# First full version of the fused LayerNorm, Mamba-style scan and gated FFN kernel, hand-synchronised over five engines in a four-trip batch loop

A Trainium2 kernel in raw Bass, reviewed for correctness before it was run.

## The reference

~~~python
import numpy as np
import jax
import jax.numpy as jnp
def _softmax(x, axis=-1):
    return jax.nn.softmax(x, axis=axis)
def _gelu(x):
    return jax.nn.gelu(x, approximate=True)
def _silu(x):
    return jax.nn.silu(x)
def _sigmoid(x):
    return jax.nn.sigmoid(x)
def _layernorm(x, axis=-1, eps=1e-05):
    m = jnp.mean(x, axis=axis, keepdims=True)
    v = jnp.var(x, axis=axis, keepdims=True)
    return (x - m) / jnp.sqrt(v + eps)
def _scatter_add(tgt, idx, src, axis=0):
    return tgt.at[idx].add(src)
def _segment_sum(src, seg, n):
    return jax.ops.segment_sum(src, seg, n)
kernel_name = 'mk_recurrent_d1_jaxref_r8_84aeb4'
def setup_inputs(seed: int=0):
    np.random.seed(seed)
    _w = jnp.asarray
    def _L0_attn_setup():
        import jax, jax.numpy as jnp
        import numpy as np
        H = 512
        D = 1024
        N = 16
        K = 4
        R = 32
        BATCH = 1
        L = 256
        EPS = 1e-06
        def _rmsnorm(x, w):
            return x * jax.lax.rsqrt(jnp.mean(x * x, axis=-1, keepdims=True) + EPS) * w
        key = jax.random.key(seed)
        ks = jax.random.split(key, 10)
        s = 0.02
        return {'hidden_states': jax.random.normal(ks[0], (BATCH, L, H), jnp.float32), 'W_in': jax.random.normal(ks[1], (2 * D, H), jnp.float32) * s, 'conv_w': jax.random.normal(ks[2], (D, K), jnp.float32) * s, 'conv_b': jax.random.normal(ks[3], (D,), jnp.float32) * s, 'Wx': jax.random.normal(ks[4], (R + 2 * N, D), jnp.float32) * s, 'dt_ln_w': jnp.ones((R,), jnp.float32), 'b_ln_w': jnp.ones((N,), jnp.float32), 'c_ln_w': jnp.ones((N,), jnp.float32), 'Wdt': jax.random.normal(ks[5], (D, R), jnp.float32) * s, 'dt_bias': jax.random.normal(ks[6], (D,), jnp.float32) * s, 'A': -jnp.exp(jax.random.normal(ks[7], (D, N), jnp.float32) * 0.5), 'D_param': jnp.ones((D,), jnp.float32), 'W_out': jax.random.normal(ks[8], (H, D), jnp.float32) * s}
    _L0_attn_in = _L0_attn_setup()
    def _L0_ffn_setup():
        import jax, jax.numpy as jnp
        import numpy as np
        HIDDEN = 512
        INTER = 1376
        key = jax.random.key(seed)
        k0, k1, k2, k3 = jax.random.split(key, 4)
        scale_h = 1.0 / np.sqrt(HIDDEN)
        scale_i = 1.0 / np.sqrt(INTER)
        return {'x': jax.random.normal(k0, (4, 32, HIDDEN), dtype=jnp.float32), 'w_gate': jax.random.normal(k1, (INTER, HIDDEN), dtype=jnp.float32) * scale_h, 'w_up': jax.random.normal(k2, (INTER, HIDDEN), dtype=jnp.float32) * scale_h, 'w_down': jax.random.normal(k3, (HIDDEN, INTER), dtype=jnp.float32) * scale_i}
    _L0_ffn_in = _L0_ffn_setup()
    _d = {'L0_attn_hidden_states': _L0_attn_in['hidden_states'], 'L0_attn_W_in': _L0_attn_in['W_in'], 'L0_attn_conv_w': _L0_attn_in['conv_w'], 'L0_attn_conv_b': _L0_attn_in['conv_b'], 'L0_attn_Wx': _L0_attn_in['Wx'], 'L0_attn_dt_ln_w': _L0_attn_in['dt_ln_w'], 'L0_attn_b_ln_w': _L0_attn_in['b_ln_w'], 'L0_attn_c_ln_w': _L0_attn_in['c_ln_w'], 'L0_attn_Wdt': _L0_attn_in['Wdt'], 'L0_attn_dt_bias': _L0_attn_in['dt_bias'], 'L0_attn_A': _L0_attn_in['A'], 'L0_attn_D_param': _L0_attn_in['D_param'], 'L0_attn_W_out': _L0_attn_in['W_out'], 'L0_ffn_w_gate': _L0_ffn_in['w_gate'], 'L0_ffn_w_up': _L0_ffn_in['w_up'], 'L0_ffn_w_down': _L0_ffn_in['w_down']}
    _x0 = _d['L0_attn_hidden_states']
    _d['L0_attn_hidden_states'] = jax.random.normal(jax.random.fold_in(jax.random.key(seed), 1), (4, 512, 512), dtype=_x0.dtype)
    del _x0
    return _d
def reference(L0_attn_hidden_states, L0_attn_W_in, L0_attn_conv_w, L0_attn_conv_b, L0_attn_Wx, L0_attn_dt_ln_w, L0_attn_b_ln_w, L0_attn_c_ln_w, L0_attn_Wdt, L0_attn_dt_bias, L0_attn_A, L0_attn_D_param, L0_attn_W_out, L0_ffn_w_gate, L0_ffn_w_up, L0_ffn_w_down):
    def _L0_attn_ref(hidden_states, W_in, conv_w, conv_b, Wx, dt_ln_w, b_ln_w, c_ln_w, Wdt, dt_bias, A, D_param, W_out):
        import jax, jax.numpy as jnp
        import numpy as np
        H = 512
        D = 1024
        N = 16
        K = 4
        R = 32
        BATCH = 1
        L = 256
        EPS = 1e-06
        def _rmsnorm(x, w):
            return x * jax.lax.rsqrt(jnp.mean(x * x, axis=-1, keepdims=True) + EPS) * w
        proj = hidden_states @ W_in.T
        u, gate = jnp.split(proj, 2, axis=-1)
        x = jnp.transpose(u, (0, 2, 1))
        x = jax.lax.conv_general_dilated(x, conv_w[:, None, :], window_strides=(1,), padding=[(K - 1, 0)], dimension_numbers=('NCH', 'OIH', 'NCH'), feature_group_count=D)
        u = jax.nn.silu(jnp.transpose(x, (0, 2, 1)) + conv_b)
        ssm_p = u @ Wx.T
        dt, Bm, Cm = jnp.split(ssm_p, [R, R + N], axis=-1)
        dt = _rmsnorm(dt, dt_ln_w)
        Bm = _rmsnorm(Bm, b_ln_w)
        Cm = _rmsnorm(Cm, c_ln_w)
        delta = jax.nn.softplus(dt @ Wdt.T + dt_bias)
        def step(state, xs):
            d_t, B_t, C_t, u_t = xs
            dA = jnp.exp(d_t[..., None] * A)
            state = dA * state + (d_t * u_t)[..., None] * B_t[:, None, :]
            y_t = jnp.einsum('bdn,bn->bd', state, C_t)
            return (state, y_t)
        init = jnp.zeros((hidden_states.shape[0], D, N), hidden_states.dtype)
        xs = (jnp.swapaxes(delta, 0, 1), jnp.swapaxes(Bm, 0, 1), jnp.swapaxes(Cm, 0, 1), jnp.swapaxes(u, 0, 1))
        _, ys = jax.lax.scan(step, init, xs)
        y = jnp.swapaxes(ys, 0, 1) + u * D_param
        y = y * jax.nn.silu(gate)
        return y @ W_out.T
    def _L0_ffn_ref(x, w_gate, w_up, w_down):
        import jax, jax.numpy as jnp
        import numpy as np
        HIDDEN = 512
        INTER = 1376
        gate = jax.nn.silu(jnp.einsum('bsh,ih->bsi', x, w_gate))
        up = jnp.einsum('bsh,ih->bsi', x, w_up)
        return jnp.einsum('bsi,hi->bsh', gate * up, w_down)
    x = L0_attn_hidden_states
    xn = _layernorm(x, axis=-1)
    s = _L0_attn_ref(xn, L0_attn_W_in, L0_attn_conv_w, L0_attn_conv_b, L0_attn_Wx, L0_attn_dt_ln_w, L0_attn_b_ln_w, L0_attn_c_ln_w, L0_attn_Wdt, L0_attn_dt_bias, L0_attn_A, L0_attn_D_param, L0_attn_W_out)
    g = _silu(_L0_ffn_ref(xn, L0_ffn_w_gate, L0_ffn_w_up, L0_ffn_w_down))
    x = x + s * g
    return x
_drawn_inputs = setup_inputs
def setup_inputs(seed=0):
    import zlib
    import numpy as np
    out = dict(_drawn_inputs(seed))
    spreads = {'L0_attn_dt_ln_w': (1.0, 0.2),
     'L0_attn_b_ln_w': (1.0, 0.2),
     'L0_attn_c_ln_w': (1.0, 0.2),
     'L0_attn_D_param': (1.0, 0.2)}
    factors = {}
    for name, (base, spread) in spreads.items():
        noise = np.random.default_rng([zlib.crc32(name.encode()), seed]).standard_normal(out[name].shape)
        drawn = base * np.exp(spread * noise) if base else spread * noise
        out[name] = jnp.asarray(drawn.astype(out[name].dtype))
    for name, factor in factors.items():
        out[name] = (out[name] * factor).astype(out[name].dtype)
    return out
~~~

## The kernel

A first version; none has passed the check yet.

The kernel computes the whole block in fp32, one batch per trip of a `Fori` loop on each engine. It runs LayerNorm, the input projection with a causal convolution and SiLU, the RMS-normed SSM parameters, and softplus. It then runs the selective scan as 32 units, with the FFN matmuls slotted between them on TensorE, and ends with gating, the output projection and the residual. ScalarE makes `dA`, GpSimd makes `dBu` and VectorE scans, over rings of three slots. The large buffer `S` is shared by the input tile, the scratch tiles, the FFN activations, the residual and the output tiles to fit SBUF.

~~~python
import numpy as np
import concourse.bass as bass
from concourse import mybir
from concourse.alu_op_type import AluOpType as ALU
from contextlib import ExitStack
NB, T, H, D, N, R, KC, I = 4, 512, 512, 1024, 16, 32, 4, 1376
P = 128
KH, KD, KI, TC = H // P, D // P, -(-I // P), T // P
HF = 2
JH = KD // HF
JQ = 2
QH = JH // JQ
UNITS = N * HF
F = R + 2 * N
LN_EPS, RMS_EPS = 1e-5, 1e-6
WD_RING, B_RING, S_RING = 3, 4, 3
def build(nc, x, w_in, w_out, w_x, w_dt, conv_w, conv_b, dt_b, a_par, d_par, ln_w, w_gu, w_dn, ident_d, out):
    fp32 = mybir.dt.float32
    ACT = mybir.ActivationFunctionType
    AX = mybir.AxisListType
    ctx = ExitStack()
    with ctx:
        def sb(name, shape):
            return ctx.enter_context(nc.sbuf_tensor("sb_" + name, shape, fp32))
        def sem(name):
            return ctx.enter_context(nc.semaphore(name))
        wout = sb("wout", [P, KD, H])
        wx = sb("wx", [P, KD, F])
        wdt = sb("wdt", [R, D])
        cw = sb("cw", [P, KD, KC])
        cb = sb("cb", [P, KD])
        dtb = sb("dtb", [P, KD])
        apar = sb("apar", [P, KD, N])
        dpar = sb("dpar", [P, KD])
        lnw = sb("lnw", [P, F])
        ident = sb("ident", [P, P])
        half = sb("half", [P, 3 * TC])
        win = sb("win", [P, KH, D])
        wgu = sb("wgu", [P, 2, 2, KH, P])
        wdn = sb("wdn", [P, WD_RING, H])
        xnT = sb("xnT", [P, KH, T])
        u = sb("u", [P, KD, T])
        delta = sb("delta", [P, KD, T])
        v = sb("v", [P, KD, T])
        ssm = sb("ssm", [P, TC, F])
        nrm = sb("nrm", [P, TC, F])
        dtB = sb("dtB", [R + N, T])
        bb = sb("bb", [P, B_RING, T])
        dA = sb("dA", [P, S_RING, JQ, T])
        dBu = sb("dBu", [P, S_RING, JQ, T])
        h = sb("h", [P, 2, JH, T])
        yT = sb("yT", [P, TC, D])
        gffn = sb("gffn", [P, TC, H])
        S = sb("S", [P, KI, T])
        stats = sb("stats", [P, TC, 6])
        mv = sb("mv", [P, TC, 2])
        rstd = sb("rstd", [P, 2, TC])
        ms = sb("ms", [P, 3, TC, 3])
        xt = S[:, 0:TC, :]
        acc_r = [S[:, 4 + r, :] for r in range(2)]
        tmp_r = [S[:, 6 + r, :] for r in range(2)]
        sg_r = [S[:, r, :] for r in range(2)]
        xres = S[:, 4:4 + TC, :]
        o_r = [S[:, 8 + r, :] for r in range(2)]
        pj = [ctx.enter_context(nc.psum_tensor(f"pj{i}", [P, T], fp32)) for i in range(4)]
        hT = [ctx.enter_context(nc.psum_tensor(f"hT{i}", [P, T], fp32)) for i in range(TC)]
        b_dram = nc.dram_tensor("b_rows", [N, T], fp32, kind="Internal").ap()
        const_in = sem("const_in")
        init_done = sem("init_done")
        x_in = sem("x_in")
        win_in = sem("win_in")
        ln_stat = sem("ln_stat")
        ln_aggr = sem("ln_aggr")
        ln_var = sem("ln_var")
        ln_rstd = sem("ln_rstd")
        xn_done = sem("xn_done")
        xT_ps = sem("xT_ps")
        xT_done = sem("xT_done")
        u_ps = sem("u_ps")
        tap0_done = sem("tap0_done")
        tap_done = sem("tap_done")
        ue_done = sem("ue_done")
        ur_done = sem("ur_done")
        u_done = sem("u_done")
        ssm_ps = sem("ssm_ps")
        sq_done = sem("sq_done")
        ms_done = sem("ms_done")
        mse_done = sem("mse_done")
        rms_done = sem("rms_done")
        nm_done = sem("nm_done")
        nrm_done = sem("nrm_done")
        dtT_ps = sem("dtT_ps")
        dtT_done = sem("dtT_done")
        b_out = sem("b_out")
        b_in = [sem(f"b_in{r}") for r in range(B_RING)]
        z_ps = sem("z_ps")
        sp_done = sem("sp_done")
        lin_done = sem("lin_done")
        del_done = sem("del_done")
        v_done = sem("v_done")
        dA_done = sem("dA_done")
        dBu_done = sem("dBu_done")
        scan_done = sem("scan_done")
        hT_ps = sem("hT_ps")
        y_done = sem("y_done")
        wgu_in = [sem(f"wgu_in{r}") for r in range(2)]
        wdn_in = [sem(f"wdn_in{r}") for r in range(WD_RING)]
        fg_ps = sem("fg_ps")
        fu_ps = sem("fu_ps")
        fe_done = sem("fe_done")
        fr_done = sem("fr_done")
        fs_done = sem("fs_done")
        f_done = sem("f_done")
        dn_used = sem("dn_used")
        ge_done = sem("ge_done")
        gr_done = sem("gr_done")
        g_done = sem("g_done")
        gt_ps = sem("gt_ps")
        yb_ps = sem("yb_ps")
        gte_done = sem("gte_done")
        gtr_done = sem("gtr_done")
        sg_done = sem("sg_done")
        yu_done = sem("yu_done")
        yg_done = sem("yg_done")
        o_ps = sem("o_ps")
        og_done = sem("og_done")
        o_done = sem("o_done")
        xr_in = sem("xr_in")
        out_dma = sem("out_dma")
        consts = [(wout, w_out), (wx, w_x), (wdt, w_dt), (cw, conv_w), (cb, conv_b), (dtb, dt_b),
                  (apar, a_par), (dpar, d_par), (ident, ident_d)]
        N_CONST = 16 * (len(consts) + 1)
        def ffn_slots(i):
            first_down = 2 * KI
            if i < first_down:
                return i // 2, i % 2, []
            share = [first_down + (t * (UNITS - first_down)) // KI for t in range(KI)]
            return None, None, [t for t in range(KI) if share[t] == i]
        block = ctx.enter_context(nc.Block())
        @block.sync
        def _(sp):
            for dst, src in consts:
                sp.dma_start(dst[:], src).then_inc(const_in, 16)
            sp.dma_start(lnw[:, :], ln_w.partition_broadcast(P)).then_inc(const_in, 16)
            with sp.Fori(0, NB) as b:
                sp.wait_ge(yg_done, b * KD)
                sp.wait_ge(sg_done, b * KD)
                sp.dma_start(xt, x[bass.ds(b, 1), :, :].rearrange("o (c p) h -> p (o c) h", p=P)).then_inc(x_in, 16)
                sp.dma_start(win[:, :, :], w_in[0]).then_inc(win_in, 16)
                sp.wait_ge(dn_used, b * KI)
                for t in range(2):
                    sp.dma_start(wgu[:, t % 2], w_gu[t]).then_inc(wgu_in[t % 2], 16)
                for t in range(WD_RING):
                    sp.dma_start(wdn[:, t, :], w_dn[t]).then_inc(wdn_in[t], 16)
                sp.wait_ge(dtT_done, b + 1)
                sp.dma_start(b_dram, dtB[R:R + N, :]).then_inc(b_out, 16)
                sp.wait_ge(b_out, (b + 1) * 16)
                for n in range(B_RING):
                    sp.dma_start(bb[:, n, :], b_dram[n, :].partition_broadcast(P)).then_inc(b_in[n], 16)
                sp.wait_ge(u_ps, (b + 1) * KD)
                sp.dma_start(win[:, :, :], w_in[1]).then_inc(win_in, 16)
                for n in range(N):
                    if n + B_RING < N:
                        sp.wait_ge(dBu_done, b * UNITS * QH + (n + 1) * HF * QH)
                        m = n + B_RING
                        sp.dma_start(bb[:, m % B_RING, :], b_dram[m, :].partition_broadcast(P)).then_inc(b_in[m % B_RING], 16)
                    if n + 2 < KI:
                        sp.wait_ge(fu_ps, b * KI + n + 1)
                        sp.dma_start(wgu[:, n % 2], w_gu[n + 2]).then_inc(wgu_in[n % 2], 16)
                for t in range(WD_RING, KI):
                    sp.wait_ge(dn_used, b * KI + t - WD_RING + 1)
                    sp.dma_start(wdn[:, t % WD_RING, :], w_dn[t]).then_inc(wdn_in[t % WD_RING], 16)
                sp.wait_ge(dn_used, (b + 1) * KI)
                sp.dma_start(xres, x[bass.ds(b, 1), :, :].rearrange("o (c p) h -> p (o c) h", p=P)).then_inc(xr_in, 16)
                for c in range(TC):
                    sp.wait_ge(o_done, b * TC + c + 1)
                    sp.dma_start(out[bass.ds(b, 1), c * P:(c + 1) * P, :].rearrange("o p h -> p (o h)"), o_r[c % 2]).then_inc(out_dma, 16)
            sp.wait_ge(out_dma, NB * TC * 16)
        @block.scalar
        def _(act):
            nc.scalar.preload_act_table_set("natural_log_exp_and_others")
            act.wait_ge(const_in, N_CONST)
            act.wait_ge(init_done, 3)
            with act.Fori(0, NB) as b:
                for k in range(KH):
                    act.wait_ge(xT_ps, b * KH + k + 1)
                    nc.scalar.copy(xnT[:, k, :], pj[k][:, :]).then_inc(xT_done, 1)
                for j in range(KD + 1):
                    if j < KD:
                        act.wait_ge(u_ps, b * KD + j + 1)
                        if j >= 2:
                            act.wait_ge(u_done, b * KD + j - 1)
                        nc.scalar.activation(acc_r[j % 2], pj[j % 4][:, :], ACT.Identity, bias=cb[:, j:j + 1],
                                             scale=cw[:, j, KC - 1:KC]).then_inc(tap0_done, 1)
                    if j > 0:
                        i = j - 1
                        act.wait_ge(tap_done, (b * KD + i + 1) * (KC - 1))
                        nc.scalar.activation(tmp_r[i % 2], acc_r[i % 2], ACT.Exp, scale=-1.0).then_inc(ue_done, 1)
                        act.wait_ge(ue_done, b * 2 * KD + 2 * i + 1)
                        nc.scalar.activation(tmp_r[i % 2], tmp_r[i % 2], ACT.Identity, bias=1.0).then_inc(ue_done, 1)
                act.wait_ge(ssm_ps, b + 1)
                p_ssm = pj[0][:, 0:TC * F].rearrange("p (c f) -> p c f", f=F)
                nc.scalar.activation(nrm[:, :, :], p_ssm, ACT.Square).then_inc(sq_done, 1)
                nc.scalar.copy(ssm[:, :, :], p_ssm).then_inc(sq_done, 1)
                act.wait_ge(dtT_ps, b + 1)
                nc.scalar.copy(dtB[:, :], pj[1][0:R + N, :]).then_inc(dtT_done, 1)
                for j in range(KD):
                    act.wait_ge(z_ps, b * KD + j + 1)
                    if j >= 2:
                        act.wait_ge(del_done, b * KD + j - 1)
                    a = acc_r[j % 2]
                    k = b * 3 * KD + 3 * j
                    nc.scalar.activation(a, pj[j % 4][:, :], ACT.Abs, bias=dtb[:, j:j + 1]).then_inc(sp_done, 1)
                    act.wait_ge(sp_done, k + 1)
                    nc.scalar.activation(a, a, ACT.Exp, scale=-1.0).then_inc(sp_done, 1)
                    act.wait_ge(sp_done, k + 2)
                    nc.scalar.activation(a, a, ACT.Ln, bias=1.0).then_inc(sp_done, 1)
                def silu_den(dst, src, done, count):
                    nc.scalar.activation(dst, src, ACT.Exp, scale=-1.0).then_inc(done, 1)
                    act.wait_ge(done, count + 1)
                    nc.scalar.activation(dst, dst, ACT.Identity, bias=1.0).then_inc(done, 1)
                for i in range(UNITS):
                    n, hf = i // HF, i % HF
                    for q in range(QH):
                        s = i * QH + q
                        if i == 0:
                            act.wait_ge(del_done, b * KD + (q + 1) * JQ)
                        elif i == 1:
                            act.wait_ge(del_done, b * KD + JH + (q + 1) * JQ)
                        if s >= S_RING:
                            act.wait_ge(scan_done, b * UNITS * QH + s - S_RING + 1)
                        for e in range(JQ):
                            j = hf * JH + q * JQ + e
                            last = nc.scalar.activation(dA[:, s % S_RING, e, 1:T], delta[:, j, 1:T], ACT.Exp,
                                                        scale=apar[:, j, n:n + 1])
                        last.then_inc(dA_done, 1)
                    if i >= 2 and i % 2 == 0 and (i - 2) // 2 < KI:
                        t = (i - 2) // 2
                        act.wait_ge(fg_ps, b * KI + t + 1)
                        if t >= TC:
                            act.wait_ge(fs_done, b * KI + t - TC + 1)
                        silu_den(gffn[:, t % TC, :], pj[2 * t % 4][:, :], fe_done, b * 2 * KI + 2 * t)
                act.wait_ge(dn_used, (b + 1) * KI)
                for c in range(TC):
                    if c == 0:
                        act.wait_ge(fs_done, (b + 1) * KI)
                    silu_den(gffn[:, c, :], pj[c][:, :], ge_done, b * 2 * TC + 2 * c)
                for j in range(KD):
                    act.wait_ge(gt_ps, b * KD + j + 1)
                    if j >= 2:
                        act.wait_ge(yg_done, b * KD + j - 1)
                    silu_den(sg_r[j % 2], pj[j % 2][:, :], gte_done, b * 2 * KD + 2 * j)
        @block.gpsimd
        def _(pool):
            pool.wait_ge(init_done, 3)
            with pool.Fori(0, NB) as b:
                pool.wait_ge(ln_var, b + 1)
                nc.gpsimd.tensor_tensor(rstd[:, 1, :], rstd[:, 0, :], half[:, 0:TC], ALU.pow).then_inc(ln_rstd, 1)
                for j in range(KD):
                    pool.wait_ge(ur_done, b * KD + j + 1)
                    nc.gpsimd.tensor_tensor(u[:, j, :], acc_r[j % 2], tmp_r[j % 2], ALU.mult).then_inc(u_done, 1)
                pool.wait_ge(mse_done, (b + 1) * 2)
                nc.gpsimd.tensor_tensor(ms[:, 2].rearrange("p c g -> p (c g)"), ms[:, 1].rearrange("p c g -> p (c g)"),
                                        half[:, :], ALU.pow).then_inc(rms_done, 1)
                for j in range(KD):
                    pool.wait_ge(sp_done, b * 3 * KD + 3 * (j + 1))
                    pool.wait_ge(lin_done, b * KD + j + 1)
                    nc.gpsimd.tensor_tensor(delta[:, j, :], acc_r[j % 2], tmp_r[j % 2], ALU.add).then_inc(del_done, 1)
                    pool.wait_ge(del_done, b * KD + j + 1)
                    nc.gpsimd.tensor_tensor(v[:, j, :], delta[:, j, :], u[:, j, :], ALU.mult).then_inc(v_done, 1)
                pool.wait_ge(v_done, (b + 1) * KD)
                for i in range(UNITS):
                    n, hf = i // HF, i % HF
                    if hf == 0:
                        pool.wait_ge(b_in[n % B_RING], b * (N // B_RING) * 16 + (n // B_RING + 1) * 16)
                    for q in range(QH):
                        s = i * QH + q
                        j = hf * JH + q * JQ
                        if s >= S_RING:
                            pool.wait_ge(scan_done, b * UNITS * QH + s - S_RING + 1)
                        nc.gpsimd.tensor_tensor(dBu[:, s % S_RING, :, :], v[:, j:j + JQ, :],
                                                bb[:, n % B_RING, :].unsqueeze(1).to_broadcast([P, JQ, T]),
                                                ALU.mult).then_inc(dBu_done, 1)
                for j in range(KD):
                    pool.wait_ge(sg_done, b * KD + j + 1)
                    pool.wait_ge(yu_done, b * KD + j + 1)
                    nc.gpsimd.tensor_tensor(u[:, j, :], u[:, j, :], sg_r[j % 2], ALU.mult).then_inc(yg_done, 1)
                pool.wait_ge(xr_in, (b + 1) * 16)
                for c in range(TC):
                    pool.wait_ge(og_done, b * TC + c + 1)
                    nc.gpsimd.tensor_tensor(o_r[c % 2], o_r[c % 2], xres[:, c, :], ALU.add).then_inc(o_done, 1)
        @block.vector
        def _(dve):
            nc.vector.memset(half[:, :], -0.5).then_inc(init_done, 1)
            for e in range(JQ):
                nc.vector.memset(dA[:, :, e, 0:1], 0.0).then_inc(init_done, 1)
            dve.wait_ge(const_in, N_CONST)
            with dve.Fori(0, NB) as b:
                dve.wait_ge(x_in, (b + 1) * 16)
                for c in range(TC):
                    nc.vector.bn_stats(stats[:, c, :], xt[:, c, :]).then_inc(ln_stat, 1)
                dve.wait_ge(ln_stat, (b + 1) * TC)
                dve.wait_ge(init_done, 3)
                for c in range(TC):
                    nc.vector.bn_aggr(mv[:, c, :], stats[:, c, :]).then_inc(ln_aggr, 1)
                dve.wait_ge(ln_aggr, (b + 1) * TC)
                nc.vector.tensor_scalar(rstd[:, 0, :], mv[:, :, 1], LN_EPS, None, ALU.add).then_inc(ln_var, 1)
                dve.wait_ge(ln_rstd, b + 1)
                for c in range(TC):
                    nc.vector.tensor_scalar(xt[:, c, :], xt[:, c, :], mv[:, c, 0:1], rstd[:, 1, c:c + 1],
                                            ALU.subtract, ALU.mult).then_inc(xn_done, 1)
                for j in range(KD):
                    dve.wait_ge(u_ps, b * KD + j + 1)
                    for k in range(1, KC):
                        if k == 1:
                            dve.wait_ge(tap0_done, b * KD + j + 1)
                        else:
                            dve.wait_ge(tap_done, (b * KD + j) * (KC - 1) + k - 1)
                        nc.vector.scalar_tensor_tensor(
                            out=acc_r[j % 2][:, k:T], in0=pj[j % 4][:, 0:T - k], scalar=cw[:, j, KC - 1 - k:KC - k],
                            in1=acc_r[j % 2][:, k:T], op0=ALU.mult, op1=ALU.add).then_inc(tap_done, 1)
                    dve.wait_ge(ue_done, b * 2 * KD + 2 * (j + 1))
                    nc.vector.reciprocal(tmp_r[j % 2], tmp_r[j % 2]).then_inc(ur_done, 1)
                dve.wait_ge(sq_done, (b + 1) * 2)
                nc.vector.tensor_reduce(ms[:, 0, :, 0:1], nrm[:, :, 0:R], AX.X, ALU.add).then_inc(ms_done, 1)
                nc.vector.tensor_reduce(ms[:, 0, :, 1:3], nrm[:, :, R:F].rearrange("p c (g n) -> p c g n", n=N),
                                        AX.X, ALU.add).then_inc(ms_done, 1)
                dve.wait_ge(ms_done, (b + 1) * 2)
                nc.vector.tensor_scalar(ms[:, 1, :, 0:1], ms[:, 0, :, 0:1], 1.0 / R, RMS_EPS, ALU.mult, ALU.add).then_inc(mse_done, 1)
                nc.vector.tensor_scalar(ms[:, 1, :, 1:3], ms[:, 0, :, 1:3], 1.0 / N, RMS_EPS, ALU.mult, ALU.add).then_inc(mse_done, 1)
                dve.wait_ge(rms_done, b + 1)
                nc.vector.tensor_tensor(nrm[:, :, 0:R], ssm[:, :, 0:R], ms[:, 2, :, 0:1].to_broadcast([P, TC, R]),
                                        ALU.mult).then_inc(nm_done, 1)
                nc.vector.tensor_tensor(nrm[:, :, R:F].rearrange("p c (g n) -> p c g n", n=N),
                                        ssm[:, :, R:F].rearrange("p c (g n) -> p c g n", n=N),
                                        ms[:, 2, :, 1:3].unsqueeze(3).to_broadcast([P, TC, 2, N]),
                                        ALU.mult).then_inc(nm_done, 1)
                dve.wait_ge(nm_done, (b + 1) * 2)
                nc.vector.tensor_tensor(nrm[:, :, :], nrm[:, :, :], lnw[:, :].unsqueeze(1).to_broadcast([P, TC, F]),
                                        ALU.mult).then_inc(nrm_done, 1)
                for j in range(KD):
                    dve.wait_ge(z_ps, b * KD + j + 1)
                    dve.wait_ge(sp_done, b * 3 * KD + 3 * j + 1)
                    if j >= 2:
                        dve.wait_ge(del_done, b * KD + j - 1)
                    nc.vector.tensor_scalar(tmp_r[j % 2], pj[j % 4][:, :], dtb[:, j:j + 1], 0.0,
                                            ALU.add, ALU.max).then_inc(lin_done, 1)
                def add_state(i, c):
                    n, hf = i // HF, i % HF
                    y = yT[:, c, hf * JH * P:(hf + 1) * JH * P]
                    cn = nrm[:, c, R + N + n:R + N + n + 1]
                    dve.wait_ge(hT_ps, b * UNITS * TC + i * TC + c + 1)
                    if n == 0:
                        nc.vector.tensor_scalar(y, hT[c][:, :], cn, None, ALU.mult).then_inc(y_done, 1)
                    else:
                        dve.wait_ge(y_done, b * UNITS * TC + (i - HF) * TC + c + 1)
                        nc.vector.scalar_tensor_tensor(out=y, in0=hT[c][:, :], scalar=cn, in1=y,
                                                       op0=ALU.mult, op1=ALU.add).then_inc(y_done, 1)
                def ffn_tile(t):
                    g, up = pj[2 * t % 4], pj[(2 * t + 1) % 4]
                    dve.wait_ge(fe_done, b * 2 * KI + 2 * (t + 1))
                    nc.vector.reciprocal(gffn[:, t % TC, :], gffn[:, t % TC, :]).then_inc(fr_done, 1)
                    if t == 8:
                        dve.wait_ge(out_dma, b * TC * 16)
                    dve.wait_ge(fr_done, b * KI + t + 1)
                    nc.vector.tensor_tensor(S[:, t, :], g[:, :], gffn[:, t % TC, :], ALU.mult).then_inc(fs_done, 1)
                    dve.wait_ge(fu_ps, b * KI + t + 1)
                    dve.wait_ge(fs_done, b * KI + t + 1)
                    nc.vector.tensor_tensor(S[:, t, :], S[:, t, :], up[:, :], ALU.mult).then_inc(f_done, 1)
                for i in range(UNITS):
                    for q in range(QH):
                        s = i * QH + q
                        dve.wait_ge(dA_done, b * UNITS * QH + s + 1)
                        dve.wait_ge(dBu_done, b * UNITS * QH + s + 1)
                        if i >= 2 and q == 0:
                            dve.wait_ge(hT_ps, b * UNITS * TC + (i - 1) * TC)
                        nc.vector.tensor_tensor_scan(
                            h[:, i % 2, q * JQ:(q + 1) * JQ, :].rearrange("p j t -> p (j t)"),
                            dA[:, s % S_RING].rearrange("p j t -> p (j t)"),
                            dBu[:, s % S_RING].rearrange("p j t -> p (j t)"),
                            0.0, ALU.mult, ALU.add).then_inc(scan_done, 1)
                        if i > 0:
                            for c in range(q * TC // QH, (q + 1) * TC // QH):
                                add_state(i - 1, c)
                    if i >= 2 and i % 2 == 0 and (i - 2) // 2 < KI:
                        ffn_tile((i - 2) // 2)
                for c in range(TC):
                    add_state(UNITS - 1, c)
                for c in range(TC):
                    dve.wait_ge(ge_done, b * 2 * TC + 2 * (c + 1))
                    nc.vector.reciprocal(gffn[:, c, :], gffn[:, c, :]).then_inc(gr_done, 1)
                    dve.wait_ge(gr_done, b * TC + c + 1)
                    nc.vector.tensor_tensor(gffn[:, c, :], pj[c][:, :], gffn[:, c, :], ALU.mult).then_inc(g_done, 1)
                for j in range(KD):
                    dve.wait_ge(yb_ps, b * KD + j + 1)
                    nc.vector.scalar_tensor_tensor(out=u[:, j, :], in0=u[:, j, :], scalar=dpar[:, j:j + 1],
                                                   in1=pj[2 + j % 2][:, :], op0=ALU.mult, op1=ALU.add).then_inc(yu_done, 1)
                    dve.wait_ge(gte_done, b * 2 * KD + 2 * (j + 1))
                    nc.vector.reciprocal(sg_r[j % 2], sg_r[j % 2]).then_inc(gtr_done, 1)
                    dve.wait_ge(gtr_done, b * KD + j + 1)
                    nc.vector.tensor_tensor(sg_r[j % 2], pj[j % 2][:, :], sg_r[j % 2], ALU.mult).then_inc(sg_done, 1)
                for c in range(TC):
                    dve.wait_ge(o_ps, b * TC + c + 1)
                    if c >= 2:
                        dve.wait_ge(out_dma, b * TC * 16 + (c - 1) * 16)
                    nc.vector.tensor_tensor(o_r[c % 2], pj[c][:, :], gffn[:, c, :], ALU.mult).then_inc(og_done, 1)
        @block.tensor
        def _(pe):
            pe.wait_ge(const_in, N_CONST)
            with pe.Fori(0, NB) as b:
                pe.wait_ge(og_done, b * TC)
                for k in range(KH):
                    for c in range(TC):
                        if k == 0:
                            pe.wait_ge(xn_done, b * TC + c + 1)
                        last = nc.tensor.transpose(pj[k][:, c * P:(c + 1) * P], xt[:, c, k * P:(k + 1) * P], ident[:, :])
                    last.then_inc(xT_ps, 1)
                pe.wait_ge(xT_done, (b + 1) * KH)
                pe.wait_ge(win_in, b * 32 + 16)
                for j in range(KD):
                    if j >= 4:
                        pe.wait_ge(tap_done, (b * KD + j - 3) * (KC - 1))
                    for k in range(KH):
                        last = nc.tensor.matmul(pj[j % 4][:, :], win[:, k, j * P:(j + 1) * P], xnT[:, k, :],
                                                start=(k == 0), stop=(k == KH - 1))
                    last.then_inc(u_ps, 1)
                pe.wait_ge(u_done, (b + 1) * KD)
                for c in range(TC):
                    for j in range(KD):
                        last = nc.tensor.matmul(pj[0][:, c * F:(c + 1) * F], u[:, j, c * P:(c + 1) * P], wx[:, j, :],
                                                start=(j == 0), stop=(j == KD - 1))
                last.then_inc(ssm_ps, 1)
                pe.wait_ge(nrm_done, b + 1)
                pe.wait_ge(const_in, N_CONST)
                for c in range(TC):
                    last = nc.tensor.transpose(pj[1][0:F, c * P:(c + 1) * P], nrm[:, c, :], ident[:, :])
                last.then_inc(dtT_ps, 1)
                pe.wait_ge(dtT_done, b + 1)
                for j in range(KD):
                    if j >= 4:
                        pe.wait_ge(lin_done, b * KD + j - 3)
                    nc.tensor.matmul(pj[j % 4][:, :], wdt[:, j * P:(j + 1) * P], dtB[0:R, :],
                                     start=True, stop=True).then_inc(z_ps, 1)
                def ffn_part(t, part):
                    if part == 0:
                        pe.wait_ge(wgu_in[t % 2], b * 16 * ((KI + 1 - t % 2) // 2) + 16 * (t // 2 + 1))
                        if t < 2:
                            pe.wait_ge(lin_done, b * KD + 6 + 2 * t)
                        else:
                            pe.wait_ge(f_done, b * KI + t - 1)
                    for k in range(KH):
                        last = nc.tensor.matmul(pj[(2 * t + part) % 4][:, :], wgu[:, t % 2, part, k, :], xnT[:, k, :],
                                                start=(k == 0), stop=(k == KH - 1))
                    last.then_inc(fu_ps if part else fg_ps, 1)
                def ffn_down(t):
                    slot, turns = t % WD_RING, (KI + WD_RING - 1 - t % WD_RING) // WD_RING
                    pe.wait_ge(wdn_in[slot], b * 16 * turns + 16 * (t // WD_RING + 1))
                    pe.wait_ge(f_done, b * KI + (KI if t == 0 else t + 1))
                    for c in range(TC):
                        last = nc.tensor.matmul(pj[c][:, :], S[:, t, c * P:(c + 1) * P], wdn[:, slot, :],
                                                start=(t == 0), stop=(t == KI - 1))
                    last.then_inc(dn_used, 1)
                for i in range(UNITS):
                    pe.wait_ge(scan_done, b * UNITS * QH + (i + 1) * QH)
                    for c in range(TC):
                        if i > 0:
                            pe.wait_ge(y_done, b * UNITS * TC + (i - 1) * TC + c + 1)
                        for j in range(JH):
                            last = nc.tensor.transpose(hT[c][:, j * P:(j + 1) * P], h[:, i % 2, j, c * P:(c + 1) * P],
                                                       ident[:, :])
                        last.then_inc(hT_ps, 1)
                    t, part, downs = ffn_slots(i)
                    if t is not None:
                        ffn_part(t, part)
                    for t in downs:
                        ffn_down(t)
                pe.wait_ge(win_in, (b + 1) * 32)
                pe.wait_ge(y_done, (b + 1) * UNITS * TC)
                pe.wait_ge(g_done, (b + 1) * TC)
                for j in range(KD):
                    if j >= 2:
                        pe.wait_ge(sg_done, b * KD + j - 1)
                    for k in range(KH):
                        last = nc.tensor.matmul(pj[j % 2][:, :], win[:, k, j * P:(j + 1) * P], xnT[:, k, :],
                                                start=(k == 0), stop=(k == KH - 1))
                    last.then_inc(gt_ps, 1)
                    for c in range(TC):
                        last = nc.tensor.transpose(pj[2 + j % 2][:, c * P:(c + 1) * P], yT[:, c, j * P:(j + 1) * P],
                                                   ident[:, :])
                    last.then_inc(yb_ps, 1)
                pe.wait_ge(yg_done, (b + 1) * KD)
                for c in range(TC):
                    for j in range(KD):
                        last = nc.tensor.matmul(pj[c][:, :], u[:, j, c * P:(c + 1) * P], wout[:, j, :],
                                                start=(j == 0), stop=(j == KD - 1))
                    last.then_inc(o_ps, 1)
def kernel(**inputs):
    import concourse.bacc as bacc
    from concourse.bass_utils import run_bass_kernel_spmd
    def get(name):
        return np.asarray(inputs[name])
    def tiles(w):
        return np.ascontiguousarray(w.reshape(-1, P, w.shape[1]).transpose(1, 0, 2))
    def pad(w):
        return np.concatenate([w, np.zeros((KI * P - I, w.shape[1]), w.dtype)])
    w_in = get("L0_attn_W_in").T
    gate_up = [pad(get(f"L0_ffn_{n}")).T.reshape(KH, P, KI, P) for n in ("w_gate", "w_up")]
    arrays = {
        "x": get("L0_attn_hidden_states"),
        "w_in": np.stack([tiles(w_in[:, :D]), tiles(w_in[:, D:])]),
        "w_out": tiles(get("L0_attn_W_out").T),
        "w_x": tiles(get("L0_attn_Wx").T),
        "w_dt": get("L0_attn_Wdt").T,
        "conv_w": tiles(get("L0_attn_conv_w")),
        "conv_b": get("L0_attn_conv_b").reshape(KD, P).T,
        "dt_b": get("L0_attn_dt_bias").reshape(KD, P).T,
        "a_par": tiles(get("L0_attn_A")),
        "d_par": get("L0_attn_D_param").reshape(KD, P).T,
        "ln_w": np.concatenate([get("L0_attn_dt_ln_w"), get("L0_attn_b_ln_w"), get("L0_attn_c_ln_w")]),
        "w_gu": np.stack(gate_up).transpose(3, 2, 0, 1, 4),
        "w_dn": pad(get("L0_ffn_w_down").T).reshape(KI, P, H),
        "ident": np.eye(P, dtype=np.float32),
    }
    nc = bacc.Bacc("TRN2", target_bir_lowering=False, num_devices=1)
    args = []
    for name in arrays:
        arrays[name] = np.ascontiguousarray(arrays[name])
        args.append(nc.dram_tensor(name, arrays[name].shape, mybir.dt.float32, kind="ExternalInput").ap())
    out = nc.dram_tensor("out", (NB, T, H), mybir.dt.float32, kind="ExternalOutput").ap()
    build(nc, *args, out)
    r = run_bass_kernel_spmd(nc, [arrays], core_ids=[0])
    return r.results[0]["out"]
~~~

## The check

The check is the build for the chip, then a run in the instruction-level simulator with its race detector on. The run must end, and the outputs must be finite and agree with the reference within bounds. The ways it can end:

A. it passes
B. a data race: two accesses to the same memory (SBUF, PSUM or DRAM) that nothing orders, a PSUM bank conflict among them
C. a semaphore race: a wait that different increments can meet, or an increment or clear that is not ordered with a wait and can change what the wait sees
D. deadlock or hang: instructions wait on each other for ever, whether the build finds the cycle, the simulator stops, or the run times out
E. NaN or inf turns up in an output or on the way
F. wrong values: finite, but they differ from the reference by more than the check allows
G. a read of memory that was never written or still holds another tile's data, or an access out of bounds
H. the build refuses the kernel: no space, an operand or instruction that the hardware rules do not allow, or a check of the builder such as low-precision accumulation
I. the chip stops the program with an error

## The review, before the run

**Space.** The SBUF tensors add up to 53,200 floats, or 212,800 bytes per partition. The Trainium skill's SBUF page leaves about 208 KiB (212,992 bytes) after the descriptor scratch. The margin is 192 bytes, and padding and built-in constants must fit in it. PSUM is exactly eight banks, `pj` 4 and `hT` 4. About 70 semaphores are used.

**PSUM.** Wherever ScalarE and VectorE read one bank, VectorE waits first: on `tap0_done`, `sp_done`, `fe_done`, `ge_done` or `gte_done`. TensorE reuses a bank only after the last reader: `tap_done` (j-3), `lin_done` (j-3), `f_done` (t-1), `y_done` of unit i-1, `sg_done` (j-1). The down projection keeps four groups open in four separate banks, and its t=0 waits for all 11 `f_done`. The four `ssm` groups in `pj[0]` run one after another. Safe.

**Scan rings.** 64 sub-steps per batch go through three slots. Writers wait `scan_done` ≥ b*64+s-2, so scan s-3 is finished. Column 0 of `dA` is zeroed once and ScalarE writes only `1:T`, so each row restarts the state. `h` is rewritten after `hT_ps` ≥ b*128+(i-1)*4, which covers unit i-2. Safe.

**Input DMA counts.** `wgu_in` gets 6 and 5 loads per batch. `wdn_in` gets 4, 4 and 3. `b_in` gets 4 per slot. The wait formulas give the same numbers. Each slot has its own semaphore, and its next load follows the consumer of the previous one. `win_in` has one load in flight at a time. `const_in` is awaited only at its total of 160. Safe.

**Aliases of `S`.** The `xt` load waits for `yg_done` and `sg_done`. `xres` waits for all `dn_used`. The next batch's `acc_r` is ordered after the residual adds through `o_done`, the sync queue and `x_in`. `S[:, 8]` and `S[:, 9]` are protected at t=8 by `out_dma` ≥ b*64, a total. Safe.

**Deadlock.** `ffn_tile(10)` runs at VectorE unit 22. Down t=0 waits for it after TensorE's unit-22 transposes, and those need nothing later. Sync leaves its row loop after `dBu_done` 48, which does not depend on the down tiles it feeds later. No cycle found.

**Values.** Convolution taps, softplus as max(z,0)+ln(1+exp(-|z|)), RMS means, zero padding of the 1376 rows, and the transposes all match the reference.

**Least trusted: the output ring.** All stores share one semaphore: `sp.dma_start(out[...], o_r[c % 2]).then_inc(out_dma, 16)`. Between stores, sync waits only for `o_done`, so store 1 may be issued while store 0 is in flight. VectorE then reuses slot 0 at c=2 behind `dve.wait_ge(out_dma, b * TC * 16 + (c - 1) * 16)`.

For b=0 that is a wait for 16, while stores 0 and 1 can contribute 32 between them. Increments of store 1 can meet a wait meant for store 0. At c=3 the wait is for 32; store 2 needs only `og_done` 3 and `o_done` 3, so it may contribute too.

The skill's DMA page says this sharing is unsound: engines finish independently, stores on one queue do not complete in order, and each in-flight slot needs its own semaphore. Eight fp32 matmuls between stores may hide it in time, but nothing orders it. The consequence would be VectorE overwriting `o_r[0]` while the store still reads it. The input rings avoid exactly this.

**Other build risks.** One is `rearrange("o p h -> p (o h)")`, which merges a size-1 dimension of unrelated stride. Another is `ALU.pow` on GpSimd. Neither can be settled from the pages.

Chances: A 0.20, B 0.08, C 0.54, D 0.02, E 0.01, F 0.02, G 0.01, H 0.11, I 0.01.

Forecast: C

## The result

The version failed with a semaphore race.

~~~text
SemaphoreRace: DVE (I-2859) waits for semaphore $167 out_dma >= 16, which can be met by SP (I-213) (incremented it to 16) and also by SP (I-221) (incremented it to 32): on hardware the wait may pass after either.
~~~

## The repair

A later version passed the same check. Against the failing version:

~~~diff
--- before.py
+++ after.py
@@ -42,7 +42,6 @@
         u = sb("u", [P, KD, T])
         delta = sb("delta", [P, KD, T])
         v = sb("v", [P, KD, T])
-        ssm = sb("ssm", [P, TC, F])
         nrm = sb("nrm", [P, TC, F])
         dtB = sb("dtB", [R + N, T])
         bb = sb("bb", [P, B_RING, T])
@@ -53,12 +52,13 @@
         gffn = sb("gffn", [P, TC, H])
         S = sb("S", [P, KI, T])
         stats = sb("stats", [P, TC, 6])
-        mv = sb("mv", [P, TC, 2])
+        mv = sb("mv", [P, 3, TC])
         rstd = sb("rstd", [P, 2, TC])
         ms = sb("ms", [P, 3, TC, 3])
         xt = S[:, 0:TC, :]
         acc_r = [S[:, 4 + r, :] for r in range(2)]
         tmp_r = [S[:, 6 + r, :] for r in range(2)]
+        ssm = S[:, 10, 0:TC * F].rearrange("p (c f) -> p c f", f=F)
         sg_r = [S[:, r, :] for r in range(2)]
         xres = S[:, 4:4 + TC, :]
         o_r = [S[:, 8 + r, :] for r in range(2)]
@@ -126,7 +126,7 @@
         og_done = sem("og_done")
         o_done = sem("o_done")
         xr_in = sem("xr_in")
-        out_dma = sem("out_dma")
+        out_dma = [sem(f"out_dma{r}") for r in range(2)]
         consts = [(wout, w_out), (wx, w_x), (wdt, w_dt), (cw, conv_w), (cb, conv_b), (dtb, dt_b),
                   (apar, a_par), (dpar, d_par), (ident, ident_d)]
         N_CONST = 16 * (len(consts) + 1)
@@ -174,8 +174,9 @@
                 sp.dma_start(xres, x[bass.ds(b, 1), :, :].rearrange("o (c p) h -> p (o c) h", p=P)).then_inc(xr_in, 16)
                 for c in range(TC):
                     sp.wait_ge(o_done, b * TC + c + 1)
-                    sp.dma_start(out[bass.ds(b, 1), c * P:(c + 1) * P, :].rearrange("o p h -> p (o h)"), o_r[c % 2]).then_inc(out_dma, 16)
-            sp.wait_ge(out_dma, NB * TC * 16)
+                    sp.dma_start(out[bass.ds(b, 1), c * P:(c + 1) * P, :].rearrange("o p h -> p (o h)"), o_r[c % 2]).then_inc(out_dma[c % 2], 16)
+            for r in range(2):
+                sp.wait_ge(out_dma[r], NB * TC * 8)
         @block.scalar
         def _(act):
             nc.scalar.preload_act_table_set("natural_log_exp_and_others")
@@ -300,14 +301,19 @@
                 for c in range(TC):
                     nc.vector.bn_stats(stats[:, c, :], xt[:, c, :]).then_inc(ln_stat, 1)
                 dve.wait_ge(ln_stat, (b + 1) * TC)
-                dve.wait_ge(init_done, 3)
-                for c in range(TC):
-                    nc.vector.bn_aggr(mv[:, c, :], stats[:, c, :]).then_inc(ln_aggr, 1)
-                dve.wait_ge(ln_aggr, (b + 1) * TC)
-                nc.vector.tensor_scalar(rstd[:, 0, :], mv[:, :, 1], LN_EPS, None, ALU.add).then_inc(ln_var, 1)
+                nc.vector.tensor_tensor(mv[:, 0, :], stats[:, :, 1], stats[:, :, 4], ALU.add).then_inc(ln_aggr, 1)
+                nc.vector.tensor_tensor(mv[:, 1, :], stats[:, :, 1], stats[:, :, 4], ALU.subtract).then_inc(ln_aggr, 1)
+                nc.vector.tensor_tensor(mv[:, 2, :], stats[:, :, 2], stats[:, :, 5], ALU.add).then_inc(ln_aggr, 1)
+                dve.wait_ge(ln_aggr, b * 6 + 3)
+                nc.vector.tensor_scalar(mv[:, 0, :], mv[:, 0, :], 0.5, None, ALU.mult).then_inc(ln_aggr, 1)
+                nc.vector.tensor_tensor(mv[:, 1, :], mv[:, 1, :], mv[:, 1, :], ALU.mult).then_inc(ln_aggr, 1)
+                nc.vector.tensor_scalar(mv[:, 2, :], mv[:, 2, :], 1.0 / H, LN_EPS, ALU.mult, ALU.add).then_inc(ln_aggr, 1)
+                dve.wait_ge(ln_aggr, b * 6 + 6)
+                nc.vector.scalar_tensor_tensor(out=rstd[:, 0, :], in0=mv[:, 1, :], scalar=0.25, in1=mv[:, 2, :],
+                                               op0=ALU.mult, op1=ALU.add).then_inc(ln_var, 1)
                 dve.wait_ge(ln_rstd, b + 1)
                 for c in range(TC):
-                    nc.vector.tensor_scalar(xt[:, c, :], xt[:, c, :], mv[:, c, 0:1], rstd[:, 1, c:c + 1],
+                    nc.vector.tensor_scalar(xt[:, c, :], xt[:, c, :], mv[:, 0, c:c + 1], rstd[:, 1, c:c + 1],
                                             ALU.subtract, ALU.mult).then_inc(xn_done, 1)
                 for j in range(KD):
                     dve.wait_ge(u_ps, b * KD + j + 1)
@@ -360,8 +366,8 @@
                     g, up = pj[2 * t % 4], pj[(2 * t + 1) % 4]
                     dve.wait_ge(fe_done, b * 2 * KI + 2 * (t + 1))
                     nc.vector.reciprocal(gffn[:, t % TC, :], gffn[:, t % TC, :]).then_inc(fr_done, 1)
-                    if t == 8:
-                        dve.wait_ge(out_dma, b * TC * 16)
+                    if t in (8, 9):
+                        dve.wait_ge(out_dma[t % 2], b * TC * 8)
                     dve.wait_ge(fr_done, b * KI + t + 1)
                     nc.vector.tensor_tensor(S[:, t, :], g[:, :], gffn[:, t % TC, :], ALU.mult).then_inc(fs_done, 1)
                     dve.wait_ge(fu_ps, b * KI + t + 1)
@@ -402,7 +408,7 @@
                 for c in range(TC):
                     dve.wait_ge(o_ps, b * TC + c + 1)
                     if c >= 2:
-                        dve.wait_ge(out_dma, b * TC * 16 + (c - 1) * 16)
+                        dve.wait_ge(out_dma[c % 2], b * TC * 8 + c // 2 * 16)
                     nc.vector.tensor_tensor(o_r[c % 2], pj[c][:, :], gffn[:, c, :], ALU.mult).then_inc(og_done, 1)
         @block.tensor
         def _(pe):
@@ -431,9 +437,8 @@
                                                 start=(j == 0), stop=(j == KD - 1))
                 last.then_inc(ssm_ps, 1)
                 pe.wait_ge(nrm_done, b + 1)
-                pe.wait_ge(const_in, N_CONST)
-                for c in range(TC):
-                    last = nc.tensor.transpose(pj[1][0:F, c * P:(c + 1) * P], nrm[:, c, :], ident[:, :])
+                for c in range(TC):
+                    last = nc.tensor.matmul(pj[1][0:F, c * P:(c + 1) * P], nrm[:, c, :], ident[:, :], start=True, stop=True)
                 last.then_inc(dtT_ps, 1)
                 pe.wait_ge(dtT_done, b + 1)
                 for j in range(KD):
~~~

## Which parts matter

Each of these was run through the same check:

- only the part of the repair at lines 56 to 62 (from `mv = sb("mv", [P, TC, 2])`) of the failing version: was refused by the build ("AssertionError: ran out of SBUF while allocating tensor sb_ms (dt.float32[128, 3, 4, 3]); need 144B, have 128B (base=229216, top=229344) /   line 531, in kernel: build(nc, *args, out) /   line 58, in build: ms = sb("ms", [P, 3, TC, 3])")
- the repair without its part at lines 45 to 45 (from `ssm = sb("ssm", [P, TC, F])`) of the failing version: was refused by the build ("AssertionError: ran out of SBUF while allocating tensor sb_ms (dt.float32[128, 3, 4, 3]); need 144B, have 128B (base=229216, top=229344) /   line 536, in kernel: build(nc, *args, out) /   line 58, in build: ms = sb("ms", [P, 3, TC, 3])")

## Why

**The fault.** All output stores count on one semaphore: `sp.dma_start(out[...], o_r[c % 2]).then_inc(out_dma, 16)` (the index is shortened here). Between the four stores of a trip, the sync engine waits only for `o_done`, `b * TC + c + 1`. It does not wait on `out_dma` there, so store c=1 can be issued while store c=0 is still in flight.

VectorE uses slot 0 again at c=2, behind `dve.wait_ge(out_dma, b * TC * 16 + (c - 1) * 16)`. That wait is meant to say that store 0 is done with `o_r[0]`.

**The arithmetic.** A threshold of 16 occurs only at b=0, c=2, where it is 0*4*16 + (2-1)*16. The t=8 wait asks for 0, 64, 128 or 192, and c=3 on the first trip asks for 32.

Before it reaches that wait, VectorE has issued its multiplies for c=0 and c=1, which wait for no store. GpSimd can therefore raise `o_done` to 2, and sync can issue both stores. Up to 32 increments can arrive for a wait of 16, and nothing orders the two stores' increments.

The message says this. SP (I-213) brought the count to 16 and SP (I-221) to 32, and by those values they are stores c=0 and c=1 of the first trip. The DVE wait may pass after either. At c=3 the same arithmetic gives a wait of 32 while store 2 may also be in flight. That place was not reported.

**What removes it.** `out_dma = [sem(f"out_dma{r}") for r in range(2)]` gives each slot its own count. The store increments `out_dma[c % 2]`, and the reuse wait becomes `dve.wait_ge(out_dma[c % 2], b * TC * 8 + c // 2 * 16)`, which is b*32+16 for both c=2 and c=3.

This is a real cure. Store c=2 needs `o_done` b*4+3, which needs the VectorE result, which comes after the wait on store 0. Across trips, `if t in (8, 9): dve.wait_ge(out_dma[t % 2], b * TC * 8)` waits for all earlier stores of a slot before `S[:, 8]` or `S[:, 9]` is written again. At each reuse wait, the increments that can have been issued add up to exactly its threshold.

The old t=8 wait asked for the total of b*64 and so covered both slots. It and the final wait of 256 changed because the semaphore was split. The final count per slot is 8 stores of 16, or 128, which is `NB * TC * 8`.

**What has nothing to do with it.** The larger `mv`, the arithmetic in place of `bn_aggr`, the removed waits inside the loop on `init_done` (VectorE) and `const_in` (TensorE), and the matmul in place of the `nrm` transpose touch neither `out_dma` nor `o_r`. Moving `ssm` into `S[:, 10]` serves space. With the larger `mv` and the separate `ssm`, the build stops at `sb_ms`: "need 144B, have 128B". Both partial runs show this, so the move makes room for the new statistics.

**Not settled.** The failing version with only the `out_dma` lines changed was not run. The message shows only one fault, so whether the LayerNorm and transpose changes answer some later fault, or were needed at all, stays open.

## On a chip

It could do harm on a chip: the Trainium skill's DMA page states that two in-flight DMAs sharing one semaphore can fill each other's count, and reports stale data seen on trn2 from such sharing. Here VectorE could overwrite `o_r[0]` while store 0 still reads it, giving wrong output rows. Whether the matmuls between the stores would hide this in practice is not shown.

## The review in hindsight

The review forecast C and named the place. The step that decided it was: "For b=0 that is a wait for 16, while stores 0 and 1 can contribute 32 between them." It did not stop at finding the increment totals correct. It asked how many stores could be in flight when the wait was pending, and found that sync waits only for `o_done` between stores.

The tool's message repeats those numbers: the wait at 16, and increments to 16 and 32. The contrast with the input rings also held, since the repair gives the output slots the per-slot semaphores that those rings already had. Its reading of the t=8 wait as safe because it asks for a total agrees with the repair, which asks for each slot's total.

"The margin is 192 bytes" was stated before padding. The partial runs show that raising `mv` from 8 to 12 floats per partition already exhausts the space, so the true slack was much smaller. This did not affect the forecast.

## What to carry to other kernels

For every DMA wait, count the increments that can have been issued by then, not only those that should have arrived. If that sum exceeds the threshold and nothing holds the later transfer back until the earlier one has completed, the later transfer can meet the wait in place of the earlier one. Give each slot of a ring its own semaphore, on the output side as on the input side, and make each slot's next transfer depend on the wait for its previous one. When one semaphore is split, recompute every wait on it, including those that guard other uses of the same memory.
